# A change to a kernel

A Trainium2 kernel in Tile. Each change is traced through the code before it is run; then its result is given, and at the end why.

## The inputs

From the reference program:

~~~python
kernel_name = 'mk_decoder_preln_d1_seqx_r4_c10cc1'
~~~

The reference program's inputs, by name, type and shape:

~~~text
x: float32 [2, 512, 1024]
pos_BxS: int32 [2, 512]
ctx_1024: float32 [2, 1024, 256]
L0_attn_q_weight: float32 [1024, 1024]
L0_attn_q_scale: float32 [1024]
L0_attn_k_weight: float32 [256, 1024]
L0_attn_k_scale: float32 [256]
L0_attn_v_weight: float32 [256, 1024]
L0_attn_v_scale: float32 [256]
L0_attn_o_weight: float32 [1024, 1024]
L0_attn_o_scale: float32 [1024]
L0_xattn_attn_read_w: float32 [256, 3, 4]
L0_xattn_attn_read_g: float32 [768]
L0_xattn_attn_read_b: float32 [768]
L0_xattn_qkv_w: float32 [3, 256, 256]
L0_xattn_attn_wod_w: float32 [264, 256]
L0_xattn_attn_wab_w: float32 [112, 256]
L0_xattn_attn_wab_b: float32 [112]
L0_xattn_attn_du_w: float32 [256, 8]
L0_xattn_attn_du_b: float32 [256]
L0_xattn_mlp_read_w: float32 [256, 2, 4]
L0_xattn_mlp_read_g: float32 [512]
L0_xattn_mlp_read_b: float32 [512]
L0_xattn_mlp_wod_w: float32 [264, 1024]
L0_xattn_mlp_wab_w: float32 [112, 1024]
L0_xattn_mlp_wab_b: float32 [112]
L0_xattn_mlp_du_w: float32 [256, 8]
L0_xattn_mlp_du_b: float32 [256]
L0_ffn_gate: float32 [8, 16]
L0_ffn_kernel: float32 [1024, 1024]
L0_ffn_bias: float32 [1024]
L0_ffn_lora_A: float32 [16, 32, 1024]
L0_ffn_lora_B: float32 [16, 1024, 32]
L0_ffn_lora_A_shared: float32 [32, 1024]
L0_ffn_lora_B_shared: float32 [1024, 32]
~~~

## The kernel

This version passes the check below. Parts that the changes do not touch are left out, as marked.

~~~python
import math
from contextlib import ExitStack
import numpy as np
import concourse.bass as bass
import concourse.tile as tile
from concourse import mybir
from concourse.masks import make_identity
from concourse._compat import with_exitstack
F32 = mybir.dt.float32
BF16 = mybir.dt.bfloat16
I32 = mybir.dt.int32
AF = mybir.ActivationFunctionType
ALU = mybir.AluOpType
AX = mybir.AxisListType
P = 128
NB = 2
S = 512
NT = S // P
D = 1024
ND = D // P
H = 256
NOUT = H + 112 + 8
EPS = 1e-5
TWO_PI = 2.0 * math.pi
def _head_bits(v, bits):
    m, e = math.frexp(v)
    return math.ldexp(math.trunc(m * 2.0**bits), e - bits)
def _centred(v):
    return v - TWO_PI * round(v / TWO_PI)
def chain(*streams):
    for stream in streams:
        yield from stream
class Kernel:
    def __init__(self, ctx, tc, a, out):
        self.tc, self.nc, self.a, self.out = tc, tc.nc, a, out
        e = ctx.enter_context
        self.cp = e(tc.tile_pool(name="const", bufs=1))
        self.sb = e(tc.tile_pool(name="sb", bufs=1))
        self.ps = e(tc.tile_pool(name="ps", bufs=1, space=bass.MemoryType.PSUM))
        dram = e(tc.tile_pool(name="dram", bufs=1, space=bass.MemoryType.DRAM))
        self.kept = [[dram.tile([P, D], F32, name=f"kept{b}{q}") for q in range(NT)] for b in range(NB)]
# ... lines 42 to 45 left out
        self.deferred = []
    def together(self, *streams):
        for _ in self.merged(*streams):
            pass
# ... lines 50 to 67 left out
    def part(self, stream, time):
        while time > 0:
            piece = next(stream, None)
            if piece is None:
                return
            yield piece
            time -= piece[0] if isinstance(piece, tuple) else piece
    def lanes(self, streams, limit):
        waiting, going = list(streams), []
        while waiting or going:
            while waiting and len(going) < limit:
                going.append([waiting.pop(0), self.now])
            lane = next((g for g in going if g[1] <= self.now), None)
            if lane is None:
                yield 0.0, min(g[1] for g in going) - self.now
                continue
            piece = next(lane[0], None)
            if piece is None:
                going.remove(lane)
                continue
            t, pause = piece if isinstance(piece, tuple) else (piece, 0.0)
            lane[1] = self.now + t + pause
            yield t
    def flush(self):
        for step in self.deferred:
            step()
        self.deferred = []
    def _name(self, what):
        self.n += 1
        return f"{self.stage}_{what}_{self.n}"
    def slab(self, shape, dtype=F32):
        return self.sb.tile(shape, dtype, tag="slab", name=self._name("slab"), bufs=12)
    def probs(self, shape, dtype=F32):
        return self.sb.tile(shape, dtype, tag="probs", name=self._name("probs"), bufs=4)
    def page(self, shape):
        return self.sb.tile(shape, F32, tag="page", name=self._name("page"), bufs=8)
    def row(self, shape, dtype=F32):
        return self.sb.tile(shape, dtype, tag="row", name=self._name("row"), bufs=10)
    def small(self, shape, tag, bufs=4):
        return self.sb.tile(shape, F32, tag=tag, name=self._name(tag), bufs=bufs)
    def const(self, shape, what, dtype=F32, tag=None):
        return self.cp.tile(shape, dtype, tag=tag or what, name=what)
    def bank(self, shape, dtype=F32):
        return self.ps.tile(shape, dtype, tag="bank", name=self._name("bank"), bufs=2)
    def pair(self):
        return self.ps.tile([P, 2, 512], F32, tag="pair", name=self._name("pair"), bufs=3)
    def pin(self, instruction):
        self.tc.keep_in_program_order(instruction)
    def mm(self, *args, **kw):
        self.pin(self.nc.tensor.matmul(*args, **kw))
    def turn_block(self, dst, src, ident):
        self.pin(self.nc.tensor.transpose(dst, src, ident))
    def evacuate(self, dst, src, by=None):
        self.turn += 1
        if by == "vector" or by is None and self.turn % 2:
            self.nc.vector.tensor_copy(dst, src)
        else:
            self.nc.scalar.copy(dst, src)
    def accumulate(self, dst, pairs):
        last = len(pairs) - 1
        for i, (l, r) in enumerate(pairs):
            self.mm(dst, lhsT=l, rhs=r, start=i == 0, stop=i == last)
    def accumulating(self, dst, pairs, each, step=8):
        last = len(pairs) - 1
        for i, (l, r) in enumerate(pairs):
            self.mm(dst, lhsT=l, rhs=r, start=i == 0, stop=i == last)
            if (i + 1) % step == 0 or i == last:
                yield each * (i % step + 1)
            if i + 1 == 2 * step:
                self.flush()
    def load(self, dst, src):
        self.tc.keep_in_program_order(self.nc.sync.dma_start(out=dst, in_=src))
    def exp_and_log(self):
        self.tc.keep_in_program_order(
            self.nc.scalar.preload_act_table_set("natural_log_exp_and_others")
        )
    def constants(self):
        nc = self.nc
        self.ident = self.const([P, P], "ident")
        make_identity(nc, self.ident)
        self.ident16 = self.const([P, P], "ident16", BF16)
        nc.vector.tensor_copy(self.ident16, self.ident)
        self.ones = self.const([P, P], "ones")
        nc.gpsimd.memset(self.ones, 1.0)
        self.ones16 = self.const([P, P], "ones16", BF16)
        nc.gpsimd.memset(self.ones16, 1.0)
        self.late = []
        for i, sign in enumerate((1, -1)):
            m = self.const([P, P], f"late{i}", BF16)
            nc.gpsimd.memset(m, 0.0)
            nc.gpsimd.affine_select(
                out=m, in_=m, compare_op=ALU.is_ge, fill=-1e30,
                base=0, pattern=[[-sign, P]], channel_multiplier=sign,
            )
            self.late.append(m)
        self.parts = [self.const([P, NT, 4, 32], f"parts{i}", BF16) for i in range(2)]
        for t in self.parts:
            nc.gpsimd.memset(t, 0.0)
        self.flip = 0
        self.eps = self.const([P, 1], "eps")
        nc.gpsimd.memset(self.eps, EPS)
        self.eye = self.const([P, 32], "eye")
        nc.vector.tensor_reduce(
            self.eye, self.ident.rearrange("p (j r) -> p r j", j=4), AX.X, ALU.add
        )
    def nan_to_num(self, dst, y, then=None):
        nc = self.nc
        m = self.row(list(y.shape))
        nc.gpsimd.tensor_scalar(dst, y, 1e6, -1e6, ALU.min, ALU.max)
        nc.gpsimd.tensor_scalar(m, y, 0.0, 0.0, ALU.mult, ALU.is_equal)
        def rest():
            self.pin(nc.vector.scalar_tensor_tensor(dst, y, 0.0, dst, ALU.max, ALU.min))
            nc.vector.copy_predicated(dst, m.bitcast(I32), y)
            if then:
                then()
        self.deferred.append(rest)
    def statistics(self, parts, n=1):
        nc = self.nc
        mv = self.small([P, n, 2], f"mv{n}")
        for o in range(n):
            st = self.small([P, 2, 6], "st")
            for i, piece in enumerate(parts[o]):
                nc.vector.bn_stats(st[:, i, :], piece)
            nc.vector.bn_aggr(mv[:, o, :], st[:, : len(parts[o])])
        r = self.small([P, n], f"rstd{n}")
        nc.scalar.activation(r, mv[:, :, 1], AF.Ln, bias=self.eps)
        nc.scalar.activation(r, r, AF.Exp, scale=-0.5)
        return mv, r
    def normalised(self, x):
        mv, r = self.statistics([[x[:, :512], x[:, 512:]]])
        self.nc.vector.tensor_scalar(x, x, mv[:, 0, 0:1], r, ALU.subtract, ALU.mult)
        return mv, r
    def transposes(self, src, g):
        t = self.bank([P, 4, P])
        for i in range(4):
            c = 4 * g + i
            self.turn_block(t[:, i, :], src[:, c * P : (c + 1) * P], self.ident)
        return t
    def transposed(self, dst, src):
        for g in range(2):
            self.evacuate(dst[:, 4 * g : 4 * g + 4, :], self.transposes(src, g))
    def addends(self, d, src):
        nc = self.nc
        rest = self.row(list(src.shape))
        nc.scalar.copy(d[0], src)
        nc.vector.tensor_tensor(rest, src, d[0], ALU.subtract)
        nc.scalar.copy(d[1], rest)
        nc.gpsimd.tensor_tensor(d[2], rest, d[1], ALU.subtract)
    def scores(self, lhs, rhs, width, stop):
        s = [self.pair() for _ in range(2)]
        for j in (2, 0, 1, 3):
            self.mm(
                s[j // 2][:, j % 2, width], lhsT=lhs(j), rhs=rhs(j), start=True, stop=stop
            )
        return s
    def maxima(self, q, k, causal, done, before):
        nc = self.nc
        mx = self.small([P, NT, 4], "mx")
        for qt in range(NT):
# ... lines 227 to 248 left out
        def turned():
            yield 0.0
            t = self.bank([P, NT, P], BF16)
            for qt in range(NT):
                self.turn_block(t[:, qt, :], parts[:, qt].rearrange("p j i -> p (j i)"), self.ident16)
            shift = self.sb.tile([P, S], BF16, tag="shift", name=self._name("shift"), bufs=8)
            nc.scalar.copy(shift, t.rearrange("p a b -> p (a b)"))
            done.append(shift)
            yield 0.4
        return turned()
    def attention(self, groups, operands, scale, causal):
        nc = self.nc
        ops = {}
        def probabilities(g, kt):
            if kt == 0:
                ops[g] = operands(g)
            q, k, _, shift, _ = ops[g]
            q0 = kt * P if causal else 0
            s = self.scores(
                lambda j: k(j, kt * P, (kt + 1) * P), lambda j: q(j, q0, S), slice(q0, S), False
            )
            for j in range(4):
                if causal:
                    self.mm(
                        s[j // 2][:, j % 2, q0 : q0 + P], lhsT=self.ident16, rhs=self.late[1],
                        start=False, stop=False,
                    )
            for j in range(4):
                r = slice(32 * j, 32 * j + 3)
                self.mm(
                    s[j // 2][:, j % 2, q0:], lhsT=self.ones16[r, :], rhs=shift[r, q0:], start=False, stop=True
                )
            p = self.probs([P, 4, S])
            for pr in range(2):
                nc.scalar.activation(p[:, 2 * pr : 2 * pr + 2, q0:], s[pr][:, :, q0:], AF.Exp, scale=scale)
            return p
        width = [1 - kt / NT if causal else 1 for kt in range(NT)]
        steps = [(g, kt) for g in range(groups) for kt in range(NT)]
        later = probabilities(*steps[0])
        before = iter(())
        yield 1.6
        for n, (g, kt) in enumerate(steps):
# ... lines 291 to 294 left out
            if kt == 0:
                out = self.bank([P, S])
            q0 = kt * P if causal else 0
            v = ops[g][2]
            for j in range(4):
                self.mm(
                    out[32 * j : 32 * j + 32, q0:], lhsT=v(kt, j), rhs=p[:, j, q0:],
                    start=kt == 0, stop=kt == NT - 1,
                )
            yield 1.1 * width[kt]
            t = next(before, None)
            if not causal and kt:
                for h in (slice(0, 2), slice(2, 4)):
                    self.pin(nc.vector.tensor_tensor(p[:, h, :], held[:, h, :], p[:, h, :], ALU.add))
            held = p
            if t is not None:
                yield t[0]
            if kt == NT - 1:
                av = self.row([P, S])
                nc.scalar.copy(av, out)
                before = self.finish(ops.pop(g)[4], av, None if causal else held)
        yield from before
    def finish(self, dst, av, added):
        nc = self.nc
        yield 0.0, 5.0
        if added is None:
            sums, at = av, 16
        else:
            t = self.bank([P, S])
            for j in range(4):
                self.mm(
                    t[32 * j : 32 * j + 32, :], lhsT=self.ones[:, :32], rhs=added[:, j, :], start=True, stop=True
                )
            sums, at = self.row([P, S]), 0
            nc.scalar.copy(sums, t)
            yield 1.1, 1.0
        t = self.bank([P, S])
        for qt in range(NT):
            self.turn_block(t[:, qt * P : (qt + 1) * P], sums[:, qt * P : (qt + 1) * P], self.ident)
        inv = self.small([P, NT, 4], "inv")
        self.pin(nc.vector.reciprocal(inv, t.rearrange("p (a j i) -> p a j i", a=NT, i=32)[:, :, :, at]))
        wide = self.row([P, NT, 4, 32])
        self.pin(nc.vector.tensor_copy(wide, inv.unsqueeze(3).to_broadcast([P, NT, 4, 32])))
        yield 0.5, 1.5
        t = self.bank([P, S])
        for qt in range(NT):
            self.turn_block(
                t[:, qt * P : (qt + 1) * P], wide[:, qt].rearrange("p j i -> p (j i)"), self.ident
            )
        dst(av, t)
        yield 0.5, 0.0
    def binary_weights(self, w, dst, chunk, first, scalar):
        nc = self.nc
        col = slice(first + chunk, first + chunk + 1)
        wn = self.page([P, D])
        self.load(wn, w[chunk * P : (chunk + 1) * P, :])
        yield 0.0, 3.0
        if scalar:
            size = self.row([P, D], BF16)
            self.pin(nc.scalar.activation(size, wn, AF.Abs, accum_out=self.mean[:, col]))
        else:
            nc.vector.tensor_reduce(self.mean[:, col], wn, AX.X, ALU.add, apply_absolute_value=True)
        nc.vector.tensor_scalar(self.mean[:, col], self.mean[:, col], 1.0 / D, 1e-8, ALU.mult, ALU.max)
        inv = self.small([P, 1], "inv_mean")
        nc.vector.reciprocal(inv, self.mean[:, col])
        yield 0.0, 4.0
        sg = self.row([P, D], BF16)
        self.pin(nc.scalar.activation(sg, wn, AF.Sign, scale=inv))
        nc.vector.tensor_tensor(self.cs[:, col], self.mean[:, col], self.wscale[:, col], ALU.mult)
        yield 0.0, 3.0
        t = self.bank([P, ND, P], BF16)
        for i in range(ND):
            self.turn_block(t[:, i, :], sg[:, i * P : (i + 1) * P], self.ident16)
        self.evacuate(dst, t)
        yield 0.6, 1.0
    def scale_rows(self, dst, first, n):
        for g in range(0, n, 4):
            m = min(4, n - g)
            t = self.bank([P, 4, P])
            for i in range(m):
                dg = self.row([P, P])
                c = first + g + i
                self.nc.vector.tensor_scalar(dg, self.ident, self.cs[:, c : c + 1], None, ALU.mult)
                self.mm(t[:, i, :], lhsT=self.ones, rhs=dg, start=True, stop=True)
            self.evacuate(dst[:, g * P : (g + m) * P], t[:, :m, :].rearrange("p a b -> p (a b)"))
            yield 0.3 * m
    def split_inputs(self, b, xt):
        def tile_of(q):
            x = self.page([P, D])
            self.load(x, self.a["x"][b * S + q * P : b * S + (q + 1) * P, :])
            self.normalised(x)
            yield 0.0, 8.0
            for g in range(2):
                t = self.transposes(x, g)
                self.addends([d[:, 4 * g : 4 * g + 4, q * P : (q + 1) * P] for d in xt], t)
                yield 0.4, 2.0
        return self.lanes([tile_of(q) for q in range(NT)], NT)
    def projections(self, b, xt, w):
        nc = self.nc
        qs = [self.slab([P, 4, S]) for _ in range(2)]
        kv = self.slab([P, 2, 2, S])
        v = kv[:, 1].rearrange("p a (c d) -> p (a c) d", d=H)
        self.qkv[b] = (qs, kv, v)
        def features(dst, cols, col):
            t = self.bank([P, S])
            yield from self.accumulating(
                t, [(cols(i), xt[n][:, i, :]) for i in range(ND) for n in range(3)], 0.217
            )
            y = self.row([P, S])
            nc.scalar.activation(y, t, AF.Copy, scale=self.cs[:, col : col + 1])
            self.nan_to_num(dst, y)
# ... lines 406 to 428 left out
    def group(self, b, g):
        qs, kv, v = self.qkv[b]
        kr = self.row([P, S])
        r0 = 32 * (g % 4)
        for j in range(4):
            self.load(kr[32 * j : 32 * j + 32, :], kv[r0 : r0 + 32, 0, g // 4, :])
        return (
            lambda j, lo, hi: qs[g // 4][32 * j : 32 * j + 32, g % 4, lo:hi],
            lambda j, lo, hi: kr[32 * j : 32 * j + 32, lo:hi],
            lambda t, j: v[:, t, 32 * g : 32 * g + 32],
        )
    def maxima_1(self, b):
        self.shifts[b] = []
        later = self.group(b, 0)
        left = iter(())
        for g in range(8):
            q, k, _ = later
            if g < 7:
                later = self.group(b, g + 1)
            left = yield from self.maxima(q, k, False, self.shifts[b], left)
        yield 0.0, 4.0
        yield from left
    def attention_1(self, b):
        nc = self.nc
        at = [self.slab([P, ND, S], BF16) for _ in range(3)]
        self.at[b] = at
        later = {0: self.group(b, 0)}
        def operands(g):
            if g < 7:
                later[g + 1] = self.group(b, g + 1)
            def normalised(av, inv):
                nc.vector.tensor_tensor(av, av, inv, ALU.mult)
                self.addends([d[:, g, :] for d in at], av)
            return *later.pop(g), self.shifts[b][g], normalised
        return self.attention(8, operands, 1.0 / math.sqrt(32.0), False)
    def output_weights(self):
        self.wo = [self.slab([P, ND, 512], BF16) for _ in range(2)]
        yield from self.lanes(
            [
                self.binary_weights(self.a["o_weight"], self.wo[c // 4][:, :, (c % 4) * P : (c % 4 + 1) * P], c, 12, True)
                for c in range(8)
            ],
            2,
        )
        self.co = self.const([P, D], "co")
        yield from self.scale_rows(self.co, 12, 8)
    def output_1(self, b):
        nc = self.nc
        at = self.at[b]
        for q in range(NT):
            x = self.page([P, D])
            self.load(x, self.a["x"][b * S + q * P : b * S + (q + 1) * P, :])
            for h in range(2):
                cols = slice(h * 512, (h + 1) * 512)
                t = self.bank([P, 512])
                yield from self.accumulating(
                    t,
                    [(at[n][:, i, q * P : (q + 1) * P], self.wo[h][:, i, :]) for i in range(ND) for n in range(3)],
                    0.217,
                )
                y = self.row([P, 512])
                nc.vector.tensor_tensor(y, t, self.co[:, cols], ALU.mult)
                clean = self.row([P, 512])
                def added(x=x, cols=cols, clean=clean, q=q, last=h == 1):
                    nc.gpsimd.tensor_tensor(x[:, cols], x[:, cols], clean, ALU.add)
                    if last:
                        self.load(self.kept[b][q][:, :], x)
                self.nan_to_num(clean, y, added)
        yield 0.0, 4.0
        self.flush()
    def tokens(self, b, q):
        return self.x[b][q // 2][:, q % 2, :]
    def rotations(self):
        nc, a = self.nc, self.a
        T = NB * NT
# ... lines 504 to 506 left out
        used = 0
        def taken(*shape):
            nonlocal used
            n = math.prod(shape)
            used += n
            t = work[:, used - n : used]
            return t if len(shape) == 1 else t.rearrange("p (a b) -> p a b", b=shape[1])
        posf = taken(T)
        nc.vector.tensor_copy(posf, pos)
        inv = taken(8)
# ... lines 517 to 524 left out
        N = T * 8
        magic = 1.5 * 2.0**23
        def rounded(dst, src, scale):
            nc.vector.tensor_scalar(dst, src, scale, magic, ALU.mult, ALU.add)
            nc.vector.tensor_scalar(dst, dst, -magic, None, ALU.add)
        def add_scaled(dst, x, scale, y):
            nc.vector.scalar_tensor_tensor(dst, x, scale, y, ALU.mult, ALU.add)
        parts = taken(3, N)
        n = taken(3, N)
# ... lines 534 to 541 left out
        nc.vector.tensor_scalar(parts[:, 2, :], high, e1, None, ALU.mult)
        small = taken(N)
        nc.vector.tensor_scalar(small, low, d - d1, None, ALU.mult)
        add_scaled(small, high, e - e1, small)
        c1 = _head_bits(TWO_PI, 12)
        c2 = _head_bits(TWO_PI - c1, 12)
        c3 = TWO_PI - c1 - c2
        def reduce_turns(x, n):
            rounded(n, x, 1.0 / TWO_PI)
            for c in (c1, c2, c3):
                add_scaled(x, n, -c, x)
        reduce_turns(parts, n)
        r = parts[:, 0, :]
        for y in (parts[:, 1, :], parts[:, 2, :], small):
            nc.vector.tensor_tensor(r, r, y, ALU.add)
        reduce_turns(r, n[:, 0, :])
        top = 3.1415925
        nc.vector.tensor_scalar(r, r, top, -top, ALU.min, ALU.max)
        sc = self.const([P, 3, N], "rotations")
        q = parts[:, 1, :]
        nc.vector.scalar_tensor_tensor(q, r, -1.0, r, ALU.mult, ALU.min)
        nc.vector.tensor_scalar(q, q, 0.5 * math.pi, None, ALU.add)
        yield 0.0, 150.0
        self.pin(nc.scalar.activation(sc[:, 0, :], r, AF.Sin))
        self.pin(nc.scalar.activation(sc[:, 1, :], q, AF.Sin))
        self.exp_and_log()
        nc.vector.tensor_scalar(sc[:, 2, :], sc[:, 0, :], -1.0, None, ALU.mult)
        self.sincos = sc
    def rotation_table(self, b):
        nc = self.nc
        toks = slice(b * NT, (b + 1) * NT)
        sin, cos, neg = (self.sincos[:, i, :].rearrange("p (t f) -> p t f", f=8)[:, toks, :] for i in range(3))
        table = self.slab([P, 3, S])
        for kind, rows in enumerate(((cos, cos, neg, sin), (cos, cos, cos, cos), (neg, sin, neg, sin))):
            pat = self.row([P, NT, 4, 4, 8])
            for i, what in enumerate(rows):
                nc.gpsimd.tensor_copy(pat[:, :, :, i, :], what.unsqueeze(2).to_broadcast([P, NT, 4, 8]))
            pat = pat.rearrange("p t s i f -> p (t s i f)")
            self.evacuate(table[:, kind, :].rearrange("p (t n) -> p t n", n=P), self.transposes(pat, 0))
            yield 0.5
        self.table[b] = table
    def read(self, x, w, gb, nout, dst, q):
        nc = self.nc
        xt = self.page([P, ND, P])
        for g in range(2):
            self.evacuate(xt[:, 4 * g : 4 * g + 4, :], self.transposes(x, g))
            yield 0.5, 0.5 + g
        n = nout * 32
        yn = self.page([P, nout, 2, 4, 32])
        for h in range(2):
            t = self.bank([P, 4, nout, 32])
            for c in range(4):
                self.mm(
                    t[:, c].rearrange("p o h -> p (o h)"), lhsT=xt[:, 4 * h + c, :], rhs=w[:, 4 * h + c, :],
                    start=True, stop=True,
                )
            self.evacuate(yn[:, :, h].rearrange("p o c h -> p c o h"), t)
            yield n / 128 * 1.0, 0.5 + 5.5 * h
        rows = [yn[:, o].rearrange("p a c h -> p (a c h)") for o in range(nout)]
        mv, rstd = self.statistics([[r] for r in rows], nout)
        for o in range(nout):
            nc.vector.tensor_scalar(
                rows[o], rows[o], mv[:, o, 0:1], rstd[:, o : o + 1], ALU.subtract, ALU.mult
            )
        yield 0.0, 3.0
        yn = yn.rearrange("p o a c h -> p (o a c h)")
        for g in range(0, 2 * nout, 4):
            m = min(4, 2 * nout - g)
            t = self.bank([P, 4, P])
            for i in range(m):
                self.turn_block(t[:, i, :], yn[:, (g + i) * P : (g + i + 1) * P], self.ident)
            for i in range(m):
                c = g + i
                self.turn += 1
                o = dst(c)[:, q * P : (q + 1) * P]
                if self.turn % 2:
                    nc.vector.tensor_scalar(
                        o, t[:, i, :], gb[:, 0, c : c + 1], gb[:, 1, c : c + 1], ALU.mult, ALU.add
                    )
                else:
                    nc.scalar.activation(
                        o, t[:, i, :], AF.Identity, scale=gb[:, 0, c : c + 1], bias=gb[:, 1, c : c + 1]
                    )
            yield 0.12 * m, 0.5
    def state_weights(self):
        a = self.a
        self.wr1 = self.const([P, 8, 96], "read1", tag="read")
        self.load(self.wr1, a["read1"])
        self.gb1 = self.const([P, 2, 6], "gain1")
        self.load(self.gb1, a["gain1"])
    def state_inputs(self, b):
        nc = self.nc
        yield from self.rotation_table(b)
        ys = [self.page([P, 2, S]) for _ in range(3)]
        self.norm[b] = {}
        def tile_of(q):
            x = self.page([P, D])
            self.load(x, self.kept[b][q][:, :])
            mv, r = self.normalised(x)
            keep = self.small([P, 2], "norm", bufs=8)
            nc.vector.tensor_copy(keep[:, 1:2], r)
            nc.vector.tensor_scalar(keep[:, 0:1], mv[:, 0, 0:1], r, -1.0, ALU.mult, ALU.mult)
            self.norm[b][q] = keep
            yield 0.0, 8.0
            yield from self.read(x, self.wr1, self.gb1, 3, lambda c: ys[c // 2][:, c % 2, :], q)
        yield from self.lanes([tile_of(q) for q in range(NT)], 2)
        yield 0.0, 1.0
        table = self.table[b]
        qq = self.slab([P, 4, S])
        kk = self.slab([P, 4, S])
        v = self.slab([P, NT, 512])
        for kind, (y, dst) in enumerate(((ys[0], qq), (ys[1], kk), (ys[1], None))):
            w = self.page([P, 2, 512])
            self.load(w, self.a["proj"][:, kind])
            for g in range(4):
                t = self.bank([P, S])
                self.accumulate(t, [(w[:, i, g * P : (g + 1) * P], y[:, i, :]) for i in range(2)])
                to = self.row([P, S]) if dst is None else dst[:, g, :]
                nc.vector.tensor_tensor(to, t, table[:, kind, :], ALU.mult)
                if dst is None:
                    nc.gpsimd.tensor_tensor(kk[:, g, :], kk[:, g, :], to, ALU.add)
                yield 1.7
        w = self.page([P, 2, H])
        self.load(w, self.a["values"])
        nc.gpsimd.memset(v.rearrange("p q (h i) -> p q h i", i=32)[:, :, :, 16:], 1.0)
        for q in range(NT):
            t = self.bank([P, H])
            self.accumulate(t, [(ys[2][:, i, q * P : (q + 1) * P], w[:, i, :]) for i in range(2)])
            self.evacuate(
                v[:, q, :].rearrange("p (h i) -> p h i", i=32)[:, :, :16], t.rearrange("p (h i) -> p h i", i=16)
            )
            yield 0.9
        self.state[b] = [
            (
                lambda j, lo, hi, g=g: qq[32 * j : 32 * j + 32, g, lo:hi],
                lambda j, lo, hi, g=g: kk[32 * j : 32 * j + 32, g, lo:hi],
                lambda t, j, g=g: v[:, t, (4 * g + j) * 32 : (4 * g + j + 1) * 32],
            )
            for g in range(4)
        ]
    def maxima_2(self, b):
        self.shifts[b] = []
        left = iter(())
        for g in range(4):
            q, k, _ = self.state[b][g]
            left = yield from self.maxima(q, k, True, self.shifts[b], left)
        yield 0.0, 4.0
        yield from left
    def attention_2(self, b):
        at = self.slab([P, 4, S])
        self.at[b] = at
        def operands(g):
            return (
                *self.state[b][g],
                self.shifts[b][g],
                lambda av, inv: self.nc.vector.tensor_tensor(at[:, g, :], av, inv, ALU.mult),
            )
        return self.attention(4, operands, 0.25, True)
    def write_weights(self, n, nk):
        a = self.a
        w = [self.slab([P, 4, NOUT]) for _ in range(nk // 4)]
        for i, t in enumerate(w):
            self.load(t, a[f"write{n}"][:, 4 * i : 4 * i + 4])
        if n not in self.small_weights:
            bias = self.const([P, 112], f"bias{n}")
            self.load(bias, a[f"bias{n}"].partition_broadcast(P))
            du = self.const([9, H], f"du{n}")
            self.load(du, a[f"du{n}"])
            self.small_weights[n] = bias, du
        return w, *self.small_weights[n]
# ... lines 712 to 749 left out
    def write(self, hs, delta, spa, out, g, bskip):
# ... lines 751 to 763 left out
        nc.scalar.activation(m, m, AF.Exp, scale=-1.0)
# ... lines 765 to 783 left out
        nc.gpsimd.tensor_tensor(hs[:, :, 3], hs[:, :, 3], k, ALU.add)
    def write_1(self, b):
        nc = self.nc
        self.x[b] = [self.slab([P, 2, D]) for _ in range(2)]
        weights = self.write_weights(1, 4)
        for q in range(NT):
            keep = self.norm[b][q]
            xs = self.tokens(b, q)
            self.load(xs, self.kept[b][q][:, :])
            nc.scalar.activation(xs, xs, AF.Identity, scale=keep[:, 1:2], bias=keep[:, 0:1])
        yield from self.write_all(b, lambda i: self.at[b][:, i, :], 4, weights)
    def mlp_weights(self):
        a = self.a
        self.wr2 = self.const([P, 8, 64], "read2", tag="read")
        self.load(self.wr2, a["read2"])
        self.gb2 = self.const([P, 2, 4], "gain2")
        self.load(self.gb2, a["gain2"])
    def mlp_inputs(self, b):
        if b == 0:
            self.mlp_weights()
        gu = self.gu[b] = [self.page([P, 2, S]) for _ in range(2)]
        yield from self.lanes(
            [
                self.read(self.tokens(b, q), self.wr2, self.gb2, 2, lambda c: gu[c // 2][:, c % 2, :], q)
                for q in range(NT)
            ],
            2,
        )
    def mlp(self, b):
        nc = self.nc
        gu = self.gu[b]
        mt = self.mt[b] = [(self.slab if b else self.probs)([P, 4, S]) for _ in range(2)]
        def context(c):
            cx = self.row([P, 4, P])
            self.load(cx, self.a["ctx"][:, :, c * P : (c + 1) * P])
            return cx
        ahead = [context(0), context(1)]
        yield 0.0, 4.0
        for c in range(ND):
            cx = ahead.pop(0)
            if c + 2 < ND:
                ahead.append(context(c + 2))
            t = self.pair()
            for h in range(2):
                self.accumulate(t[:, h, :], [(cx[:, 2 * h + i, :], gu[h][:, i, :]) for i in range(2)])
            sg = self.row([P, S])
            nc.scalar.activation(sg, t[:, 0, :], AF.Silu)
            nc.vector.tensor_tensor(mt[c // 4][:, c % 4, :], t[:, 1, :], sg, ALU.mult)
            yield 3.4
        self.exp_and_log()
    def write_2(self, b):
        nc = self.nc
        mt = self.mt[b]
        if b == 0:
            self.w2 = self.write_weights(2, ND)
        yield from self.write_all(b, lambda i: mt[i // 4][:, i % 4, :], ND, self.w2)
        for q in range(NT):
            xs = self.tokens(b, q)
            kept = self.page([P, D])
            self.load(kept, self.kept[b][q][:, :])
            nc.gpsimd.tensor_tensor(xs, xs, kept, ALU.add)
    def factors(self):
        nc, a = self.nc, self.a
        gate = self.const([P, 4, 8], "gate")
        gt = a["gate"].rearrange("(c j) b -> j c b", j=4)
        for j in range(4):
            self.load(gate[32 * j : 32 * j + 32], gt[j : j + 1].to_broadcast([32, 4, 8]))
        gm = self.page([P, 4, 8, 32])
        for c in range(4):
            nc.vector.tensor_tensor(
                gm[:, c],
                gate[:, c, :].unsqueeze(2).to_broadcast([P, 8, 32]),
                self.eye.unsqueeze(1).to_broadcast([P, 8, 32]),
                ALU.mult,
            )
        gm = gm.rearrange("p c b r -> p c (b r)")
        la = [self.probs([P, 2, D]) for _ in range(2)]
        for i in range(2):
            self.load(la[i], a["lora_A"][:, 2 * i : 2 * i + 2])
        yield 0.0, 10.0
        self.ae = self.slab([P, ND, 256])
        for i in range(0, ND, 2):
            t = self.bank([P, 2, 256])
            for k in range(2):
                self.accumulate(
                    t[:, k, :], [(la[c // 2][:, c % 2, (i + k) * P : (i + k + 1) * P], gm[:, c, :]) for c in range(4)]
                )
                yield 1.8
            self.evacuate(self.ae[:, i : i + 2, :], t)
        lb = [self.probs([P, 2, D]) for _ in range(2)]
        for i in range(2):
            self.load(lb[i], a["lora_B"][:, 2 * i : 2 * i + 2])
        self.be = self.slab([P, 2, D])
        for b in range(2):
            for h in range(2):
                t = self.bank([P, 512])
                self.accumulate(
                    t,
                    [
                        (gm[:, c, b * P : (b + 1) * P], lb[c // 2][:, c % 2, h * 512 : (h + 1) * 512])
                        for c in range(4)
                    ],
                )
                self.evacuate(self.be[:, b, h * 512 : (h + 1) * 512], t)
                yield 3.4
    def dense_weights(self):
        nc, a = self.nc, self.a
        sa = self.page([P, D])
        self.load(sa, a["shared_A"])
        sbt = self.page([P, D])
        self.load(sbt, a["shared_B"])
        self.wk = []
        for h in range(2):
            for g in range(2):
                cols = slice(h * 512, (h + 1) * 512)
                w = self.probs([P, 4, 512])
                self.load(w, a["kernel"][g * 512 : (g + 1) * 512, cols].rearrange("(i p) o -> p i o", p=P))
                yield 0.0, 8.0
                t = [self.pair() for _ in range(2)]
                for j in range(4):
                    r = slice(32 * j, 32 * j + 32)
                    i = 4 * g + j
                    self.mm(
                        t[j // 2][:, j % 2, :], lhsT=sa[r, i * P : (i + 1) * P], rhs=sbt[r, cols], start=True, stop=True
                    )
                for k in range(2):
# ... lines 910 to 912 left out
                yield 1.8
        self.bias = self.page([P, D])
        self.load(self.bias, a["bias"].partition_broadcast(P))
    def dense(self, b):
        nc = self.nc
        xt = [self.slab([P, 4, S]) for _ in range(2)]
        def tile_of(q):
            xs = self.tokens(b, q)
            mv, r = self.statistics([[xs[:, :512], xs[:, 512:]]])
            xn = self.page([P, D])
            nc.vector.tensor_scalar(xn, xs, mv[:, 0, 0:1], r, ALU.subtract, ALU.mult)
            nc.gpsimd.tensor_tensor(xs, xs, self.bias, ALU.add)
            yield 0.0, 5.0
            for g in range(2):
                self.evacuate(xt[g][:, :, q * P : (q + 1) * P], self.transposes(xn, g))
                yield 0.4, 0.5
        yield from self.lanes([tile_of(q) for q in range(NT)], 2)
# ... lines 930 to 941 left out
        for q in range(NT):
# ... lines 943 to 945 left out
            for h in range(2):
                cols = slice(h * 512, (h + 1) * 512)
                yield from self.accumulating(
                    t[:, h, :],
                    [(xt[i // 4][:, i % 4, toks], self.wk[2 * h + i // 4][:, i % 4, :]) for i in range(ND)]
                    + [(axe[slot, :], self.be[slot, b, cols])],
                    0.86, 3,
                )
            y = self.page([P, D])
            nc.vector.tensor_tensor(
                y.rearrange("p (h n) -> p h n", h=2), t, self.tokens(b, q).rearrange("p (h n) -> p h n", h=2), ALU.add
            )
            self.load(self.out[b * S + q * P : b * S + (q + 1) * P, :], y)
    def build(self):
        a = self.a
        self.small_weights = {}
        self.qkv, self.shifts, self.at, self.x = {}, {}, {}, {}
        self.table, self.norm, self.state, self.mt, self.gu = {}, {}, {}, {}, {}
        self.constants()
        self.exp_and_log()
        self.wscale = self.const([P, 20], "wscale")
        self.load(self.wscale, a["w_scales"])
        self.mean = self.const([P, 20], "mean")
        self.cs = self.const([P, 20], "cs")
        xt = [[make([P, ND, S], BF16) for _ in range(3)] for make in (self.slab, self.probs)]
        wkv = self.slab([P, ND, 512], BF16)
        wq = [self.slab([P, ND, 512], BF16) for _ in range(2)]
        self.cv = self.const([P, H], "cv")
        keys = self.lanes(
            [
                self.binary_weights(a[n], wkv[:, :, at + c * P : at + (c + 1) * P], c, first, n == "v_weight")
                for n, first, at in (("k_weight", 8, 0), ("v_weight", 10, H))
                for c in range(2)
            ],
# ... lines 980 to 983 left out
                self.binary_weights(a["q_weight"], wq[c // 4][:, :, (c % 4) * P : (c % 4 + 1) * P], c, 0, c % 2 == 1)
                for c in range(8)
            ],
            2,
        )
        self.together(
            ("inputA", self.split_inputs(0, xt[0]), 1.0), ("keys", chain(keys, self.scale_rows(self.cv, 10, 2)), 0.8)
        )
        w = (wq, wkv)
        first = self.projections(0, xt[0], w)
        self.together(("projA", self.part(first, 30.0), 1.0), ("queries", queries, 0.3))
        maxima = self.maxima_1(0)
        self.together(
            ("projA", first, 1.0), ("maxA", self.part(maxima, 14.0), 0.42), ("inputB", self.split_inputs(1, xt[1]), 0.2)
        )
        self.together(
            ("projB", self.projections(1, xt[1], w), 1.0), ("maxA", maxima, 0.45), ("wo", self.output_weights(), 0.2)
        )
        self.together(("attA", self.attention_1(0), 1.0), ("rot", self.rotations(), 1.0))
        self.together(("outA", self.output_1(0), 1.0), ("maxB", self.maxima_1(1), 1.0))
        self.state_weights()
        self.together(("attB", self.attention_1(1), 1.0), ("stateA", self.state_inputs(0), 0.5))
        self.together(("outB", self.output_1(1), 1.0), ("maxC", self.maxima_2(0), 0.35))
        self.together(("attC", self.attention_2(0), 0.6), ("stateB", self.state_inputs(1), 1.0))
        self.together(
            ("factor", self.factors(), 1.0), ("maxD", self.maxima_2(1), 0.6), ("writeA", self.write_1(0), 0.8)
        )
        self.together(("attD", self.attention_2(1), 1.0), ("readA", self.mlp_inputs(0), 0.5))
        self.together(("mlpA", self.mlp(0), 1.0), ("writeB", self.write_1(1), 0.9))
        self.together(("writeC", self.write_2(0), 1.0), ("readB", self.mlp_inputs(1), 0.5))
        dense = chain(self.dense_weights(), self.dense(0))
        self.together(("mlpB", self.mlp(1), 1.0), ("denseA", self.part(dense, 16.0), 0.6))
        self.together(("writeD", self.write_2(1), 1.0), ("denseA", dense, 1.0))
        self.together(("denseB", self.dense(1), 1.0))
@with_exitstack
def kernel_body(ctx: ExitStack, tc: tile.TileContext, a, out):
    Kernel(ctx, tc, a, out).build()
def _columns(v):
    return v.reshape(-1, P).T
def _rows(w):
    return w.reshape(-1, P, w.shape[1]).transpose(1, 0, 2)
def _read_blocks(w):
    o = w.shape[1]
    blocks = np.zeros((8, 32, 4, o, 32), w.dtype)
    for h in range(32):
        blocks[:, h, :, :, h] = w.reshape(8, 32, o, 4)[:, h].transpose(0, 2, 1)
    return blocks.reshape(8, P, o * 32).transpose(1, 0, 2)
def _slots(w, order):
    halves = w.reshape(16, 2, 8, H)
    slots = np.zeros((16, 4, 8, H), w.dtype)
    for i, half in enumerate(order):
        slots[:, i] = halves[:, half]
    return _rows(slots.reshape(512, H).T)
def _write(wod, wab, slotted):
    w = np.concatenate([wod[:H], wab, wod[H:]]).T
    if slotted:
        full = np.zeros((16, 32, NOUT), w.dtype)
        full[:, :16] = w.reshape(16, 16, NOUT)
        w = full.reshape(512, NOUT)
    return _rows(w)
def _layout(inputs):
    g = {k: np.asarray(v) for k, v in inputs.items()}
    at, xa, ff = "L0_attn_", "L0_xattn_", "L0_ffn_"
    qkv = g[xa + "qkv_w"]
    a = {
        "x": g["x"].reshape(NB * S, D),
        "pos": _columns(g["pos_BxS"].reshape(-1)),
        "ctx": g["ctx_1024"].transpose(0, 2, 1).reshape(4, P, D).transpose(1, 0, 2),
        "w_scales": np.concatenate([_columns(g[at + f"{n}_scale"]) for n in "qkvo"], axis=1),
        "read1": _read_blocks(g[xa + "attn_read_w"]),
        "read2": _read_blocks(g[xa + "mlp_read_w"]),
        "gain1": np.stack([_columns(g[xa + f"attn_read_{n}"]) for n in "gb"], axis=1),
        "gain2": np.stack([_columns(g[xa + f"mlp_read_{n}"]) for n in "gb"], axis=1),
        "proj": np.stack(
            [
# ... lines 1059 to 1076 left out
        "shared_A": np.tile(g[ff + "lora_A_shared"], (4, 1)),
        "shared_B": np.tile(g[ff + "lora_B_shared"].T, (4, 1)),
# ... lines 1079 to 1082 left out
def kernel(**inputs):
# ... lines 1084 to 1087 left out
    for name, v in _layout(inputs).items():
        arrays[f"in_{name}_dram"] = v
        args[name] = nc.dram_tensor(
            f"in_{name}_dram", v.shape, mybir.dt.from_np(v.dtype), kind="ExternalInput"
        ).ap()
    out = nc.dram_tensor("out_0_dram", (NB * S, D), F32, kind="ExternalOutput").ap()
# ... lines 1094 to 1098 left out
~~~

## The check

Each version is built for the chip and then run in the instruction-level simulator with its race detector on. The run must end, and the outputs must be finite and agree with the reference within bounds. A version can fail by a data race, a semaphore race, a deadlock, NaN or inf, wrong values, a read of memory that it has not written, or a refusal by the build. The simulator fills memory that was never written with NaN and refuses most reads of bytes that still belong to an earlier tile. Tile gives a tile its slot at its first write; tiles of one tag take their slots in the order in which the code first writes them, while other ready work may be reordered; a deadlock over slots is found when the kernel is built.

## Change 1, to the kernel above

~~~diff
--- before.py
+++ after.py
@@ -164,6 +164,11 @@
         for t in self.parts:
             nc.gpsimd.memset(t, 0.0)
         self.flip = 0
+        self.spread = self.const([P, P], "spread")
+        nc.vector.tensor_copy(
+            self.spread.rearrange("p (j i) -> p j i", j=4),
+            self.ident.rearrange("p (j i) -> p j i", j=4)[:, :, 16:17].to_broadcast([P, 4, 32]),
+        )
         self.eps = self.const([P, 1], "eps")
         nc.gpsimd.memset(self.eps, EPS)
         self.eye = self.const([P, 32], "eye")
@@ -317,32 +322,19 @@
     def finish(self, dst, av, added):
         nc = self.nc
         yield 0.0, 5.0
+        t = self.bank([P, S])
         if added is None:
-            sums, at = av, 16
+            self.mm(t, lhsT=self.spread, rhs=av, start=True, stop=True)
         else:
-            t = self.bank([P, S])
             for j in range(4):
                 self.mm(
                     t[32 * j : 32 * j + 32, :], lhsT=self.ones[:, :32], rhs=added[:, j, :], start=True, stop=True
                 )
-            sums, at = self.row([P, S]), 0
-            nc.scalar.copy(sums, t)
-            yield 1.1, 1.0
-        t = self.bank([P, S])
-        for qt in range(NT):
-            self.turn_block(t[:, qt * P : (qt + 1) * P], sums[:, qt * P : (qt + 1) * P], self.ident)
-        inv = self.small([P, NT, 4], "inv")
-        self.pin(nc.vector.reciprocal(inv, t.rearrange("p (a j i) -> p a j i", a=NT, i=32)[:, :, :, at]))
-        wide = self.row([P, NT, 4, 32])
-        self.pin(nc.vector.tensor_copy(wide, inv.unsqueeze(3).to_broadcast([P, NT, 4, 32])))
-        yield 0.5, 1.5
-        t = self.bank([P, S])
-        for qt in range(NT):
-            self.turn_block(
-                t[:, qt * P : (qt + 1) * P], wide[:, qt].rearrange("p j i -> p (j i)"), self.ident
-            )
-        dst(av, t)
-        yield 0.5, 0.0
+        inv = self.row([P, S])
+        nc.scalar.activation(inv, t, AF.Ln)
+        nc.scalar.activation(inv, inv, AF.Exp, scale=-1.0)
+        yield 1.1, 1.0
+        dst(av, inv)
     def binary_weights(self, w, dst, chunk, first, scalar):
         nc = self.nc
         col = slice(first + chunk, first + chunk + 1)
@@ -580,16 +572,34 @@
             self.evacuate(table[:, kind, :].rearrange("p (t n) -> p t n", n=P), self.transposes(pat, 0))
             yield 0.5
         self.table[b] = table
-    def read(self, x, w, gb, nout, dst, q):
-        nc = self.nc
-        xt = self.page([P, ND, P])
-        for g in range(2):
-            self.evacuate(xt[:, 4 * g : 4 * g + 4, :], self.transposes(x, g))
-            yield 0.5, 0.5 + g
+    def halves(self, dst, src):
+        n = dst.shape[1] // 2
+        self.nc.vector.tensor_copy(dst[:, :n], src[:, :n])
+        self.nc.scalar.copy(dst[:, n:], src[:, n:])
+    def read(self, x, w, gb, nout, dst, q, wide=False):
+        nc = self.nc
         n = nout * 32
-        yn = self.page([P, nout, 2, 4, 32])
+        if wide:
+            room = self.probs([P, 2, D])
+            xt = room[:, 0].rearrange("p (b t) -> p b t", b=ND)
+            yn = room[:, 1, : 8 * n].rearrange("p (o a c h) -> p o a c h", o=nout, a=2, c=4)
+        else:
+            xt = self.page([P, ND, P])
+            yn = self.page([P, nout, 2, 4, 32])
+        if wide:
+            t = self.pair().rearrange("p a (b t) -> p (a b) t", b=4)
+            for i in range(ND):
+                self.turn_block(t[:, i, :], x[:, i * P : (i + 1) * P], self.ident)
+            self.halves(xt, t)
+            yield 1.2, 1.2
+        else:
+            for g in range(2):
+                self.evacuate(xt[:, 4 * g : 4 * g + 4, :], self.transposes(x, g))
+                yield 0.5, 0.5 + g
+        ts = self.pair() if wide else None
         for h in range(2):
-            t = self.bank([P, 4, nout, 32])
+            t = ts[:, h, : 4 * n] if wide else self.bank([P, 4 * n])
+            t = t.rearrange("p (c o h) -> p c o h", c=4, o=nout)
             for c in range(4):
                 self.mm(
                     t[:, c].rearrange("p o h -> p (o h)"), lhsT=xt[:, 4 * h + c, :], rhs=w[:, 4 * h + c, :],
@@ -605,9 +615,10 @@
             )
         yield 0.0, 3.0
         yn = yn.rearrange("p o a c h -> p (o a c h)")
-        for g in range(0, 2 * nout, 4):
-            m = min(4, 2 * nout - g)
-            t = self.bank([P, 4, P])
+        per = 8 if wide else 4
+        for g in range(0, 2 * nout, per):
+            m = min(per, 2 * nout - g)
+            t = self.pair().rearrange("p a (b t) -> p (a b) t", b=4) if wide else self.bank([P, 4, P])
             for i in range(m):
                 self.turn_block(t[:, i, :], yn[:, (g + i) * P : (g + i + 1) * P], self.ident)
             for i in range(m):
@@ -629,10 +640,10 @@
         self.load(self.wr1, a["read1"])
         self.gb1 = self.const([P, 2, 6], "gain1")
         self.load(self.gb1, a["gain1"])
-    def state_inputs(self, b):
-        nc = self.nc
-        yield from self.rotation_table(b)
-        ys = [self.page([P, 2, S]) for _ in range(3)]
+    def state_inputs(self, b, wide):
+        nc = self.nc
+        both = self.slab([P, 2, 2, S])
+        ys = [both[:, 0], both[:, 1], self.page([P, 2, S])]
         self.norm[b] = {}
         def tile_of(q):
             x = self.page([P, D])
@@ -643,7 +654,7 @@
             nc.vector.tensor_scalar(keep[:, 0:1], mv[:, 0, 0:1], r, -1.0, ALU.mult, ALU.mult)
             self.norm[b][q] = keep
             yield 0.0, 8.0
-            yield from self.read(x, self.wr1, self.gb1, 3, lambda c: ys[c // 2][:, c % 2, :], q)
+            yield from self.read(x, self.wr1, self.gb1, 3, lambda c: ys[c // 2][:, c % 2, :], q, wide)
         yield from self.lanes([tile_of(q) for q in range(NT)], 2)
         yield 0.0, 1.0
         table = self.table[b]
@@ -857,7 +868,7 @@
                 ALU.mult,
             )
         gm = gm.rearrange("p c b r -> p c (b r)")
-        la = [self.probs([P, 2, D]) for _ in range(2)]
+        la = [self.slab([P, 2, D]) for _ in range(2)]
         for i in range(2):
             self.load(la[i], a["lora_A"][:, 2 * i : 2 * i + 2])
         yield 0.0, 10.0
@@ -868,9 +879,9 @@
                 self.accumulate(
                     t[:, k, :], [(la[c // 2][:, c % 2, (i + k) * P : (i + k + 1) * P], gm[:, c, :]) for c in range(4)]
                 )
-                yield 1.8
             self.evacuate(self.ae[:, i : i + 2, :], t)
-        lb = [self.probs([P, 2, D]) for _ in range(2)]
+            yield 3.6
+        lb = [self.slab([P, 2, D]) for _ in range(2)]
         for i in range(2):
             self.load(lb[i], a["lora_B"][:, 2 * i : 2 * i + 2])
         self.be = self.slab([P, 2, D])
@@ -1002,12 +1013,13 @@
         self.together(("attA", self.attention_1(0), 1.0), ("rot", self.rotations(), 1.0))
         self.together(("outA", self.output_1(0), 1.0), ("maxB", self.maxima_1(1), 1.0))
         self.state_weights()
-        self.together(("attB", self.attention_1(1), 1.0), ("stateA", self.state_inputs(0), 0.5))
-        self.together(("outB", self.output_1(1), 1.0), ("maxC", self.maxima_2(0), 0.35))
-        self.together(("attC", self.attention_2(0), 0.6), ("stateB", self.state_inputs(1), 1.0))
         self.together(
-            ("factor", self.factors(), 1.0), ("maxD", self.maxima_2(1), 0.6), ("writeA", self.write_1(0), 0.8)
-        )
+            ("attB", self.attention_1(1), 1.0), ("table", chain(self.rotation_table(0), self.rotation_table(1)), 0.1)
+        )
+        self.together(("outB", self.output_1(1), 1.0), ("stateA", self.state_inputs(0, True), 1.0))
+        self.together(("maxC", self.maxima_2(0), 0.4), ("stateB", self.state_inputs(1, False), 1.0))
+        self.together(("attC", self.attention_2(0), 1.0), ("factor", self.factors(), 0.6))
+        self.together(("maxD", self.maxima_2(1), 1.0), ("writeA", self.write_1(0), 0.8))
         self.together(("attD", self.attention_2(1), 1.0), ("readA", self.mlp_inputs(0), 0.5))
         self.together(("mlpA", self.mlp(0), 1.0), ("writeB", self.write_1(1), 0.9))
         self.together(("writeC", self.write_2(0), 1.0), ("readB", self.mlp_inputs(1), 0.5))
~~~

### Trace

1. Hunks in order.
   - `constants`: new const `spread` [P, P] F32, 512 B per partition.
   - `finish`: one `bank` tile plus one `row` tile replace the transposes, `sums`, `inv` (small tag) and `wide`. Reciprocal becomes Ln then Exp, and the yields shrink.
   - `read`: new `wide` path with one `probs` tile `room` and `pair` tiles in PSUM; new helper `halves`.
   - Final loop of `read`: `per` is 8 on a pair, else 4 on a bank.
   - `state_inputs`: new argument; `ys[0]` and `ys[1]` live in slab `both`; the table call is removed.
   - `factors`: `la` and `lb` move from `probs` to `slab`; the yield moves after the evacuation.
   - `build`: phases regrouped.

2. Contents of `spread`. The source is `self.ident` viewed p j i at `[:, :, 16:17]`, broadcast over 32. So spread[k, 32j+i] = ident[k, 32j+16]. The vector copy follows `make_identity`. With `lhsT=self.spread, rhs=av`, output row 32j+i is av row 32j+16. Is that row the sum? In the causal case v slots are 32 wide and `memset(... [:, :, :, 16:], 1.0)` makes columns 16..31 ones, so row 32j+16 of `out` is the sum of probabilities. All rows of av are finite, because at kt=0 q0=0 and every column is written, so the zero products add nothing. The output is 512 fp32, one bank. Closed.

3. Non-causal branch. `lhsT=self.ones[:, :32]` sums `added[:, j, :]` over 128 partitions and writes rows 32j..32j+31, all equal. The old code picked index 0 and broadcast it to the same rows. The row layout agrees, so the two transposes were only a way to take reciprocals in a narrow form.

4. Ln then Exp(-1). Could an argument be zero or negative? The argument is a sum of exponentials after the shift, positive for every query because the diagonal key is in the causal range. Exp(-Ln s) is 1/s. The Trainium skill gives Exp an error of up to 165 ULP measured, about 2e-5 relative, and the probabilities already pass through the same Exp. The skill also puts exp and ln in one set, `natural_log_exp_and_others`, which `exp_and_log` selects. In attA the rotations use Sin on the same engine, but the Exp of `probabilities` was already free to mix with it, and a pass puts a load before any activation that needs one. Ln reads PSUM and writes SBUF on ScalarE, which is legal. `dst(av, inv)` is now SBUF with SBUF on VectorE, both from partition 0.

5. Does `dst` still run in time? `finish` now yields (0, 5), then (1.1, 1.0), then runs `dst` and ends. The printed loop calls `next(before, None)` once per kt. For group g+1: kt=0 gives the first pause, kt=1 does the matmuls and Ln/Exp, and kt=2 runs `dst` and returns None, which `if t is not None` accepts. At kt=3 `before` is replaced, after its own `next`. The last group ends by `yield from before`. Lines 291 to 294 are left out; an extra advance there could only bring `dst` earlier. `held` is read at the second `next`, as before, so the life of that probs tile does not grow.

6. Bank slots, two. Attention holds `out` over a group, and `finish` takes one `t` and reads it without a yield between. Table: `transposes` and `evacuate` have no yield between. Factors: the old yield sat between the two k accumulations with the bank held. Now both accumulations and the evacuation are one piece, so beside attC the demand is `out` plus one. outB holds one bank through `accumulating`; stateA's later banks are momentary. No cycle here.

7. Pair slots, three. In wide `read`, the transposing `t` is written and evacuated in one piece. `ts` is held over the yield between h=0 and h=1. Two lanes can each hold `ts`, total two, leaving one for a third momentary tile. `output_1` takes no pair. Maxima run in the maxC phase with `wide=False`, so their pairs do not meet the wide ones.

8. Shapes of the wide path. `pair()` [P, 2, 512] as p (a b) t with b=4 is 8 blocks of 128, blocks 0..3 in the first bank and 4..7 in the second. `halves` gives n=4: VectorE reads the first bank, ScalarE the second. `room[:, 0]` is 1024 floats, 8×128. `room[:, 1, : 8 * n]` with n=96 is 768 = 3·2·4·32. `ts[:, h, :384]` is 4·3·32, inside one bank. The last loop runs once with m=6, filling blocks 0..5, all written before they are read. ScalarE and VectorE alternate on a bank there; the dependency tracker orders same-bank pairs of engines. Every matmul there is a single start/stop group, so clearing the bank's written-bits loses nothing. The narrow bank [P, 4n] carries the same order c, o, h.

9. Slab slots, twelve.
   - attB: qkv[1] 3, wo 2, at 3, tables 2: 10.
   - outB with stateA: at 3, wo 2, tables 2, `both` 1, qq, kk, v 3: 11.
   - maxC with stateB: state 3, table 1, both 1, state 3: 8.
   - attC with factor: states 6, at 1, la 2, ae 1: 10. `lb` brings 12. `be` needs a slab; the readers of `la` all stand earlier in code, so it is released. Steady 11.
   - maxD with writeA: state 3, at 1, ae and be 2, x 2, weights 1: 9.

   Nowhere does a thirteenth wait on a later release. Each slab is at most 8 KiB, and `both` is exactly 8192 B.

10. Probs and pages. Wide rooms: two lanes, two slots of four, and attention_1(1) is over. attC uses probs alone now that `la` and `lb` are slabs. Pages in outB with stateA: up to two x pages awaiting the deferred add, one `ys[2]`, two lane pages, later `w`: under eight. stateB narrow: one plus two per lane gives five. Rows: the outB deferred step keeps y, m and clean, and stateA adds one `to`.

11. Order of producers. `sincos` is finished in attA before the tables in attB. `self.table[0]` and `[1]` are set before stateA and stateB. `state[0]` is set in the outB phase before maxC; `state[1]` in the maxC phase before maxD. kept[1] is stored by `output_1(1)`, whose final `flush` falls in the outB phase, before stateB loads it. `at[0]` is reassigned by `attention_2(0)` after outA and read by writeA. `ae` and `be` exist before dense. Shifts: 4 for C and 4 for D fit in eight.

12. Space. Growth is 512 B for `spread`, less the dropped `inv` small tag (64 B × 4), about 256 B net. Tiles of `write` and `rotations` are left out, so the total cannot be formed. The `merged` stream scheduler is also left out; stream names and weights keep their form.

13. Weighing. No certain fault appeared. The riskiest new access is the held `ts` pair across a yield in two lanes, closed by three pair slots and the absence of any pair in `output_1`; next is the `be` slab, closed by the finished readers of `la`. Remaining risks are slot pressure in unprinted code and a tight SBUF total. The forecast is a pass.

Verdict before the run: it passes the check (chance of passing: 80 in 100).

### Result

The version passed the check. It also gave the right result on a Trainium2 chip.

## Why change 1 passed

A near version deadlocked:

~~~text
DeadlockException: Deadlock detected!
Tile attC_bank_1116_5845 (needed by I-5846, InstMatmult from kernel.py::117) is waiting for a slot of tag 'bank' of pool 'ps' (bufs=2); all of that tag's slots are held by attC_bank_1108_5793, factor_bank_1115_5840.
If the tiles on a line above must be live at the same time, raise bufs= for their tag or give some of them another tag.
  line 1106, in kernel: with tile.TileContext(nc) as tc:
~~~

From that version to this one:

~~~diff
--- before.py
+++ after.py
@@ -880,6 +880,6 @@
                     t[:, k, :], [(la[c // 2][:, c % 2, (i + k) * P : (i + k + 1) * P], gm[:, c, :]) for c in range(4)]
                 )
-                yield 1.8
             self.evacuate(self.ae[:, i : i + 2, :], t)
+            yield 3.6
         lb = [self.slab([P, 2, D]) for _ in range(2)]
         for i in range(2):
~~~

The tightest place is the `bank` tag, with two slots. `attention` takes `out` at kt 0 and keeps it through the group, across yields. `finish` takes another bank while the next group's `out` is held. Change 1 runs `factors` beside `attC`, so a bank that `factors` keeps across a yield would be a third.

Here both `accumulate` calls of the k loop and `self.evacuate(self.ae[:, i : i + 2, :], t)` come before `yield 3.6`. The factor bank is filled and read within one piece, and no attention matmul can be placed inside it.

The near version had `yield 1.8` inside the k loop. Its message names `factor_bank_1115` and `attC_bank_1108` as holders, and a matmul waiting for `attC_bank_1116`; these are likely the half-filled factor tile, `out` and the `t` of `finish`. `mm` pins matmuls to program order, so factor's second half stood behind the waiting matmul and the factor bank could not be released. The slot rule comes from the message, the pinning from the code.

The kernel before the change had the same inner yield, but beside `maxD` and `writeA`. The printed part of `maxima` takes and copies out its bank between yields, and no attention `out` was live there.

The trace in hindsight. The forecast was right. Step 6 decided it: it saw that the old yield kept a bank between the two k accumulations, and that the new piece leaves `out` plus one beside `attC`. Recounts agree: slab peaks of 11 with `stateA` and 12 with `lb`, two live pages per lane in the narrow `read`, six blocks in the wide final loop, 256 B net growth. Step 13 ranked the held `ts` pair above the bank, though the near version failed on the bank; two held of three pairs is sound. Steps 5, 9 and 12 touched left-out lines of `attention`, `write` and `merged`. The pass settles the doubts about slot pressure and SBUF space, and the chip run gave the right result with Ln then Exp as reciprocal.

To carry over. When a change interleaves a generator with a different partner, count for each tag the tiles that each stream holds across a yield. With matmuls pinned to program order, a half-filled PSUM tile held over a yield can take the slot that the partner's next pinned matmul needs.
